# A change to a kernel

A Trainium2 kernel in raw Bass. Each change is traced through the code before it is run; then its result is given, and at the end why.

## The inputs

From the reference program:

~~~python
kernel_name = 'mk_lm_tower_d1_tok_ids256_r4_9adb26'
~~~

The reference program's inputs, by name, type and shape:

~~~text
x: int32 [32, 256]
L0_tok_a_n: float32 [50257, 64]
L0_tok_b_n: float32 [50257, 64]
L0_tok_rule_transform: float32 [100, 64, 64]
L0_tok_token_rules: int32 [50257]
L0_tok_proj_w: float32 [64, 64]
L0_tok_proj_b: float32 [64]
L0_attn_w_qkv: float32 [1536, 64]
L0_attn_w_out: float32 [64, 512]
L0_attn_b_out: float32 [64]
L0_ffn_Wg: float32 [64, 8]
L0_ffn_bg: float32 [8]
L0_ffn_W1: float32 [8, 64, 128]
L0_ffn_b1: float32 [8, 128]
L0_ffn_W2: float32 [8, 128, 64]
L0_ffn_b2: float32 [8, 64]
~~~

## The kernel

This version passes the check below. Parts that the changes do not touch are left out, as marked.

~~~python
from contextlib import ExitStack
import concourse.bass as bass
from concourse import mybir
from concourse.alu_op_type import AluOpType as ALU
F32, F16, BF16 = mybir.dt.float32, mybir.dt.float16, mybir.dt.bfloat16
I32, U32 = mybir.dt.int32, mybir.dt.uint32
ACT = mybir.ActivationFunctionType
AX = mybir.AxisListType
P = 128
EPS = 1e-5
PI = 3.141592653589793
ROUND = 12582912.0
RSQRT_SEED = 1597463007.0
NEWTON = 3
FAR = -1e30
# ... lines 16 to 27 stand in the diff
def program(nc, x, tables, rule_transform, token_rules, proj_w, proj_b, w_qkv, w_out, b_out,
            wg, bg, w1, b1, w2, b2, out):
    B, S = x.shape
    V, NR = token_rules.shape[0], rule_transform.shape[0]
    D = proj_w.shape[0]
    H = w_qkv.shape[0] // (3 * D)
    E, _, HID = w1.shape
    T = B * S
    TPS = S // P
    NC = T // P
    W = 32
    SLOTS = T // W + NR
    SPT = P // W
    NG = SLOTS // SPT
    assert SLOTS % SPT == 0
    NPOS = SLOTS * W
    GB = 8
    NB_FULL, NB_REST = NG // GB, NG % GB
    NBATCH = NB_FULL + (NB_REST > 0)
    QB = GB * SPT
    SPG = 2
    TG = SPG * TPS
    NGRP = B // SPG
    GT = TG * P
    RB = 4
    CPB = 5
    with ExitStack() as ctx:
        def sb(name, shape, dt):
            return ctx.enter_context(nc.sbuf_tensor(name, shape, dt))
        def sem(name):
            return ctx.enter_context(nc.semaphore(name))
        bank = [ctx.enter_context(nc.psum_tensor(f"bank{i}", [P, 512], F32)) for i in range(8)]
# ... lines 60 to 62 left out
        tile_iota = sb("tile_iota", [P, NG], BF16)
        freq = sb("freq", [P, D], F32)
        slot_iota = sb("slot_iota", [P, SLOTS], F32)
        expert_iota = sb("expert_iota", [P, E], F32)
        before = sb("before", [P, P], BF16)
# ... lines 68 to 71 left out
        eye_16 = sb("eye_16", [P, P], F16)
        eye_bf = sb("eye_bf", [P, P], BF16)
        center = sb("center", [D, D], F32)
        far = sb("far", [2 * E, E, HID], BF16)
        half_pi = sb("half_pi", [P, 1], F32)
        zeros = sb("zeros", [P, NR], F32)
        ids = sb("ids", [P, NC], I32)
        rules_i = sb("rules_i", [P, NC], I32)
# ... lines 80 to 82 left out
        rows = sb("rows", [P, NG * 2 * D], F32)
        has = rows[:, 0:NC * NR // 2].bitcast(BF16)
        run = rows[:, NC * NR // 2:(2 * NC + 1) * NR // 2].bitcast(BF16)
        has3 = has.rearrange("p (c r) -> p c r", r=NR)
        run3 = run.rearrange("p (c r) -> p c r", r=NR)
        trig_flat = sb("trig", [P, NG * 2 * D], F32)
        trig = trig_flat[:, :].rearrange("p (t a d) -> p t a d", a=2, d=D)
        tot_i = sb("tot_i", [P, NR], I32)
        tot_j = sb("tot_j", [P, NR], I32)
        slots_f = sb("slots_f", [P, NR], F32)
        slots_end = sb("slots_end", [P, NR], F32)
        start_i = sb("start_i", [P, NR], I32)
# ... lines 95 to 98 left out
        pos_i = sb("pos_i", [P, NC], I32)
        pos_t = sb("pos_t", [P, NC], I32)
        pos_p = sb("pos_p", [P, NC], F32)
        pos_g = sb("pos_g", [P, NC], F32)
        id_t = sb("id_t", [P, NC], I32)
# ... lines 104 to 107 left out
        is_tile = sb("is_tile", [P, NH, 2, NG], BF16)
        spos_f = sb("spos_f", [P, NG], F32)
        spos_i = sb("spos_i", [P, NG], I32)
        col_i = sb("col_i", [P, 1], I32)
        col_j = sb("col_j", [P, 1], I32)
# ... lines 113 to 116 left out
        slot_at = sb("slot_at", [1, NBATCH * QB], I32)
# ... lines 118 to 126 left out
        wkv_h = sb("wkv_h", [P, 2 * H * D], F16)
        wkv_l = sb("wkv_l", [P, 2 * H * D], F16)
# ... lines 129 to 137 left out
        w1_h = sb("w1_h", [P, E, HID], F16)
        w1_l = sb("w1_l", [P, E, HID], F16)
# ... lines 140 to 143 left out
        wg_3 = sb("wg_3", [P, 3, E], BF16)
        b2f = sb("b2f", [2 * E, D], F32)
        b2_r = sb("b2_r", [2 * E, D], F32)
        b2_3 = sb("b2_3", [2 * E, 3, D], BF16)
        bg_all = sb("bg_all", [P, E], F32)
        bo_all = sb("bo_all", [P, D], F32)
        taken = [0]
        def later(name, shape, dt):
            n = 1
            for k in shape[1:]:
# ... lines 154 to 180 stand in the diff
        xs = later("xs", [P, TG, H, D], F32)
        g_sb = later("g_sb", [D, SPG, H * D], F32)
        t_sb = later("t_sb", [P, H // 2, SPG, D], F32)
# ... lines 184 to 193 stand in the diff
        top_f = later("top_f", [P, TG, 2], F32)
# ... lines 195 to 201 stand in the diff
        ids_in, const_made = sem("ids_in"), sem("const_made")
        rules_in = [sem(f"rules_in{i}") for i in range(RB)]
        fold_in, qkv_in, wo_in, w1_in, w2_in, small_in = (
            sem(n) for n in ("fold_in", "qkv_in", "wo_in", "w1_in", "w2_in", "small_in"))
        cleared = sem("cleared")
# ... lines 207 to 226 left out
            sem(n) for n in ("feats_steps", "feats_ready", "feats_turned", "feats_t_ready"))
        slots_mapped, mapped_ready, mapped_out = (
            sem(n) for n in ("slots_mapped", "mapped_ready", "mapped_out"))
        h_in = [sem(f"h_in{i}") for i in range(NGRP)]
# ... lines 231 to 237 stand in the diff
        x2_turned, x2_t_ready = sem("x2_turned"), sem("x2_t_ready")
        gate_done, mask_turned, mask_t_ready = sem("gate_done"), sem("mask_turned"), sem("mask_t_ready")
        w1_done, gelu_ready, w2_done = sem("w1_done"), sem("gelu_ready"), sem("w2_done")
# ... lines 241 to 248 stand in the diff
        halves = 2 * TG
        block = ctx.enter_context(nc.Block())
        @block.sync
        def _(sp):
            sp.dma_start(ids[:, :].rearrange("p (b s) -> p b s", s=TPS),
                         x.rearrange("b (p s) -> p b s", s=TPS)).then_inc(ids_in, 16)
# ... lines 255 to 266 left out
            sp.wait_ge(cleared, 3)
# ... lines 268 to 270 left out
            sp.dma_start(bo_all[:, :], b_out.partition_broadcast(P)).then_inc(small_in, 16)
            posv = by_position[0:NB_FULL * QB * W, :].rearrange("(k q p) d -> k p q d", p=W, q=QB)
            with sp.Fori(0, NB_FULL) as k:
# ... lines 274 to 280 left out
            outv = out.rearrange("(g q) (p s) d -> g p q (s d)", q=SPG, s=TPS)
            with sp.Fori(0, NGRP) as g:
                sp.wait_ge(out_ready, g + 1)
                sp.dma_start(outv[g], outb[:, :, :].rearrange("p (q s) d -> p q (s d)", s=TPS)
                             ).then_inc(out_sent, 16)
            sp.wait_ge(out_sent, 16 * NGRP)
        @block.gpsimd
        def _(pool):
            c = Steps(pool, const_made)
# ... lines 290 to 302 left out
            c.then(pool.memset(far[:, :, :], 0.0))
            c.then(pool.affine_select(far[:, :, :], far[:, :, :], pattern=[[-1, E], [0, HID]],
                                      compare_op=ALU.not_equal, fill=FAR, base=0, channel_multiplier=1))
            for t, n, first in ((rule_iota, NR, 0), (part_iota, P, 0), (tile_iota, NG, 0), (freq, D, 1),
                                (slot_iota, SLOTS, 0), (expert_iota, E, 0)):
                c.then(pool.iota(t[:, :], pattern=[[1, n]], base=first, channel_multiplier=0,
                                 allow_small_or_imprecise_dtypes=True))
            assert c.n == CONSTS
# ... lines 311 to 317 left out
            for k in range(NBATCH):
                for t in range(k * GB, min(k * GB + GB, NG)):
                    pool.indirect_dma_start(rows[:, t * 2 * D:(t + 1) * 2 * D], None, tables,
# ... lines 321 to 325 left out
            pool.wait_ge(rows_in[NBATCH - 1], 16 * (NG - (NBATCH - 1) * GB))
# ... lines 327 to 329 left out
            for g in range(NGRP):
# ... lines 331 to 337 left out
            pool.wait_ge(h_in[NGRP - 1], 16 * TG)
            pool.sem_inc(h_arrived, 1)
        @block.scalar
        def _(act):
            act.wait_ge(wc_done, 1)
            act.activation(wc[:, 0:H, :], bank[4][0:D, :].rearrange("p (h d) -> p h d", d=D), ACT.Copy).then_inc(wc_ready, 1)
            act.activation(wc[:, H:2 * H, :], bank[5][0:D, :].rearrange("p (h d) -> p h d", d=D), ACT.Copy).then_inc(wc_ready, 1)
            act.wait_ge(wot_done, 1)
            act.activation(wo_t[:, :, :], bank[7][0:D, :].rearrange("p (h d) -> p h d", d=D), ACT.Copy).then_inc(wot_ready, 1)
# ... lines 347 to 349 left out
            for i in range(2):
                act.activation(p_t[:, :, i * D:(i + 1) * D],
                               bank[2][:, 0:H // 2 * D].rearrange("p (h d) -> p h d", d=D), ACT.Copy).then_inc(pq_ready, 1)
            act.activation(q_w[:, :, :], bank[3][0:D, :].rearrange("p (h d) -> p h d", d=D), ACT.Copy,
                           scale=1.0 / S).then_inc(pq_ready, 1)
            with act.Fori(0, FOLD_LOOPS) as k:
                for j in range(4):
                    act.wait_ge(folded_done, 4 * k + j + 1)
                    act.activation(fold[0:D + 1, bass.ds(FOLD * (4 * k + j), FOLD)], bank[j][0:D + 1, 0:FOLD],
                                   ACT.Copy).then_inc(folded, 1)
# ... lines 360 to 365 left out
            def batch_evac(k, tiles):
                wait_past(act, slots_mapped, 4 * k)
                for j in range(2):
                    n = min(max(tiles - 4 * j, 0), 4)
                    if n:
                        act.wait_ge(feats_turned, 2 * k + j + 1)
                        act.activation(feats_t[0:D + 1, 4 * j * P:(4 * j + n) * P], bank[4 + j][0:D + 1, 0:n * P],
                                       ACT.Copy).then_inc(feats_t_ready, 1)
                wait_past(act, mapped_out, 16 * k)
                for j in range(4):
                    n = min(max(tiles * SPT - 8 * j, 0), 8)
                    if n:
                        act.wait_ge(slots_mapped, 4 * k + j + 1)
                        ins = act.activation(mapped[:, 8 * j * D:(8 * j + n) * D], bank[j][0:W, 0:n * D], ACT.Copy)
                ins.then_inc(mapped_ready, 1)
            batch_evac(0, GB)
            with act.Fori(1, NB_FULL) as k:
# ... lines 383 to 392 stand in the diff
                act.activation(sq[:, j % 4, :], bank[j % 2][:, :], ACT.Square).then_inc(sq_ready, 1)
            def g_evac(g):
                for s in range(SPG):
                    act.wait_ge(g_done, SPG * g + s + 1)
                    act.activation(g_sb[:, s, :], bank[2 + s][0:D, :], ACT.Copy).then_inc(g_ready, 1)
            def t_evac(g):
                wait_past(act, m_done, g)
                for s in range(SPG):
# ... lines 401 to 414 stand in the diff
                wait_past(act, w2_done, E * g + e - 1)
                act.activation(hid[:, e % 2, :], bank[4 + e % 2][:, :], ACT.Gelu, bias=b1t[:, e:e + 1],
                               scale=scale_dn[:, 2 * H + e:2 * H + e + 1]).then_inc(gelu_ready, 1)
            def y_evac(g):
# ... lines 419 to 455 stand in the diff
            pe.wait_ge(cleared, 4)
            pe.wait_ge(qkv_in, 16)
            for i in range(2):
                ins = pe.matmul(bank[4 + i][0:D, :], center[:, :],
# ... lines 460 to 487 left out
            with pe.Fori(1, FOLD_LOOPS) as k:
# ... lines 489 to 511 left out
            for c in range(NC):
                pe.wait_ge(cols_ready, 3 * c + 3)
                pe.matmul(bank[6][:, 0:2 * NG], is_part[:, c % NH, :],
# ... lines 515 to 542 left out
            pe.wait_ge(cleared, 8)
            batch(0, GB)
            with pe.Fori(1, NB_FULL) as k:
# ... lines 546 to 550 left out
            def x1_turn(g):
                pe.wait_ge(ln1_steps, LN_STEPS * (g + 1))
                wait_past(pe, sq_ready, halves * g)
                for t in range(TG):
# ... lines 555 to 575 stand in the diff
            def times_q(g):
                for s in range(SPG):
                    pe.wait_ge(g_ready, SPG * g + s + 1)
                    pe.sem_inc(pe_waited, 1)
                    for h in range(H):
                        ins = pe.matmul(bank[2 + s][h % 2 * D:(h % 2 + 1) * D, h // 2 * D:(h // 2 + 1) * D],
                                        g_sb[:, s, h * D:(h + 1) * D], q_w[:, h, :], start=True, stop=True)
                    ins.then_inc(t_done, 1)
            def p_times(g):
                pe.wait_ge(t_ready, SPG * (g + 1))
                for h in range(H // 2):
# ... lines 587 to 612 stand in the diff
                pe.wait_ge(mask_steps, MASK_STEPS * (g + 1))
                for t in range(TG):
# ... lines 615 to 687 stand in the diff
            dve.memset(ones_f[:, :], 1.0).then_inc(cleared, 1)
            dve.memset(b2f[:, :], 0.0).then_inc(cleared, 1)
            dve.memset(run3[:, 0, :], 0.0).then_inc(cleared, 1)
            dve.memset(zeros[:, :], 0.0).then_inc(cleared, 1)
            dve.memset(half_pi[:, :], PI / 2).then_inc(cleared, 1)
            dve.memset(feats[:, :, D:D + 1], 1.0).then_inc(cleared, 1)
            dve.memset(feats_t[D:P, :], 0.0).then_inc(cleared, 1)
            dve.memset(fold[D:P, :], 0.0).then_inc(cleared, 1)
            dve.memset(slot_at[:, :], 0).then_inc(cleared, 1)
            dve.wait_ge(cleared, 10)
            s = Steps(dve, prep_steps)
            dve.wait_ge(wc_ready, 2)
            t3 = wtmp[0:D, :].rearrange("p (g d) -> p g d", d=D)
            s.then(dve.tensor_tensor(t3, wc[:, :, :], wc[:, :, :], ALU.mult))
            s.then(dve.tensor_reduce(fro[:, 0:2 * H], t3, AX.X, ALU.add))
            dve.wait_ge(w1_in, 32)
            t3 = wtmp[0:D, :].rearrange("p (e h) -> p e h", h=HID)
            s.then(dve.tensor_tensor(t3, w1f[0:D, :, :], w1f[0:D, :, :], ALU.mult))
            dve.tensor_reduce(fro[:, 2 * H:2 * H + E], t3, AX.X, ALU.add).then_inc(fro_ready, 1)
            dve.wait_ge(fro_done, 1)
            dve.tensor_scalar(fro_all[:, :], bank[6][:, 0:2 * H + E], 1e-20, None, ALU.add).then_inc(fro_copied, 1)
            dve.wait_ge(root_ready, 1)
            s.then(dve.reciprocal(scale_up[:, :], fro_root[:, :]))
            s.then(dve.tensor_scalar(scale_up[:, :], scale_up[:, :], 1024.0, None, ALU.mult))
            s.then(dve.reciprocal(scale_dn[:, :], scale_up[:, :]))
            s.then(dve.tensor_scalar(inv_c2[:, :], scale_dn[:, 0:2 * H], 1.0 / D, None, ALU.mult))
            s.then(dve.tensor_tensor(inv_c2[:, :], inv_c2[:, :], scale_dn[:, 0:2 * H], ALU.mult))
            dve.wait_ge(wt_done, 1)
            for i in range(2):
                ins = dve.tensor_tensor(wtmp[:, i * H * D:(i + 1) * H * D].rearrange("p (h d) -> p h d", d=D),
                                        bank[i][:, :].rearrange("p (h d) -> p h d", d=D),
                                        scale_up[:, i * H:(i + 1) * H].unsqueeze(2).broadcast_to([P, H, D]), ALU.mult)
# ... lines 720 to 723 left out
            s.then(dve.tensor_tensor(w1f[:, :, :], w1f[:, :, :],
                                     scale_up[:, 2 * H:2 * H + E].unsqueeze(2).broadcast_to([P, E, HID]), ALU.mult))
            s.then(dve.tensor_copy(w1_h[:, :, :], w1f[:, :, :]))
            s.then(dve.tensor_tensor(w1_l[:, :, :], w1f[:, :, :], w1_h[:, :, :], ALU.subtract))
            dve.wait_ge(small_in, 16 * 6)
            for full, rest, parts in ((wgf, wg_r, wg_3), (b2f, b2_r, b2_3)):
                s.then(dve.tensor_copy(parts[:, 0, :], full[:, :]))
                s.then(dve.tensor_tensor(rest[:, :], full[:, :], parts[:, 0, :], ALU.subtract))
# ... lines 732 to 736 left out
            s = Steps(dve, sort_steps)
            dve.wait_ge(const_made, CONSTS)
            s.then(dve.tensor_scalar(id_t[:, :], ids[:, :], 8, None, ALU.logical_shift_right))
# ... lines 740 to 743 left out
            for b in range(RB):
                dve.wait_ge(rules_in[b], 16 * n)
                s.then(dve.tensor_copy(rules_bf[:, b * n:(b + 1) * n], rules_i[:, b * n:(b + 1) * n]))
                s.then(dve.tensor_tensor(has3[:, b * n:(b + 1) * n, :],
                                         rules_bf[:, b * n:(b + 1) * n].unsqueeze(2).broadcast_to([P, n, NR]),
                                         rule_iota[:, :].unsqueeze(1).broadcast_to([P, n, NR]), ALU.is_equal))
                for c in range(b * n, (b + 1) * n):
                    ins = dve.tensor_tensor(run3[:, c + 1, :], run3[:, c, :], has3[:, c, :], ALU.add)
# ... lines 752 to 757 left out
            s.then(dve.tensor_tensor_scan(slots_end[:, :], slots_f[:, :], zeros[:, :], 0.0, ALU.add, ALU.add))
            s.then(dve.tensor_tensor(tot_j[:, :], slots_end[:, :], slots_f[:, :], ALU.subtract))
            s.then(dve.tensor_scalar(start_i[:, :], tot_j[:, :], 1, None, ALU.logical_shift_right))
            s.then(dve.tensor_scalar(start_a[:, :], start_i[:, :], 2.0 * W / P, None, ALU.mult))
            s.then(dve.tensor_scalar(start_i[:, :], tot_j[:, :], 1, None, ALU.bitwise_and))
            dve.tensor_scalar(start_b[:, :], start_i[:, :], float(W) / P, None, ALU.mult).then_inc(starts_ready, 1)
            s.then(dve.tensor_copy(col_i[0:NR, :], bank[1][0:NR, 0:1]))
            s.then(dve.tensor_scalar(col_j[0:NR, :], col_i[0:NR, :], float(W - 1), None, ALU.add))
            s.then(dve.tensor_scalar(col_i[0:NR, :], col_j[0:NR, :], 5, None, ALU.logical_shift_right))
# ... lines 767 to 772 left out
            s.then(dve.tensor_scalar(slot_f[:, 0:SLOTS], bank[1][0:1, 0:SLOTS], float(NR - 1), float(D),
                                     ALU.min, ALU.mult))
            dve.tensor_copy(slot_at[:, 0:SLOTS], slot_f[:, 0:SLOTS]).then_inc(slots_ready, 1)
            for k in range(RANK_BANKS):
                c0, c1 = k * CPB, min(k * CPB + CPB, NC)
                dve.wait_ge(ranks_done, k + 1)
                s.then(dve.tensor_tensor(ranked[:, 0:(c1 - c0) * NR], bank[2 + k % 4][:, 0:(c1 - c0) * NR],
                                         has[:, c0 * NR:c1 * NR], ALU.mult))
                dve.tensor_reduce(pos_f[:, c0:c1], ranked[:, 0:(c1 - c0) * NR].rearrange("p (c r) -> p c r", r=NR),
                                  AX.X, ALU.add).then_inc(ranks_used, 1)
# ... lines 783 to 787 left out
            s.then(dve.tensor_scalar(pos_t[:, :], pos_i[:, :], 7, None, ALU.logical_shift_right))
            s.then(dve.tensor_copy(pos_g[:, :], pos_t[:, :]))
            for c in range(NC):
# ... lines 791 to 794 left out
                dve.tensor_scalar(is_tile[:, c % NH, 0, :], tile_iota[:, :], pos_g[:, c:c + 1], id_hi[:, c:c + 1],
                                  ALU.is_equal, ALU.mult).then_inc(cols_ready, 1)
                dve.tensor_scalar(is_tile[:, c % NH, 1, :], tile_iota[:, :], pos_g[:, c:c + 1], id_lo[:, c:c + 1],
                                  ALU.is_equal, ALU.mult).then_inc(cols_ready, 1)
            dve.wait_ge(cols_used, NC)
            s.then(dve.tensor_copy(spos_f[:, :], bank[6][:, NG:2 * NG]))
            s.then(dve.scalar_tensor_tensor(spos_f[:, :], bank[6][:, 0:NG], 256.0, spos_f[:, :], ALU.mult, ALU.add))
            dve.tensor_copy(spos_i[:, :], spos_f[:, :]).then_inc(sorted_ready, 1)
            lo, hi = trig[:, :, 0, :], trig[:, :, 1, :]
            s.then(dve.tensor_tensor(lo, spos_f[:, :].unsqueeze(2).broadcast_to([P, NG, D]),
                                     freq[:, :].unsqueeze(1).broadcast_to([P, NG, D]), ALU.mult))
            s.then(dve.tensor_scalar(hi, lo, 1.0 / V, ROUND, ALU.mult, ALU.add))
            s.then(dve.tensor_scalar(hi, hi, ROUND, float(V), ALU.subtract, ALU.mult))
            dve.tensor_tensor(hi, lo, hi, ALU.subtract).then_inc(angles_ready, 1)
            dve.wait_ge(trig_ready, 3)
            def features(k, tiles):
                dve.wait_ge(rows_arrived, k + 1)
                wait_past(dve, feats_turned, 2 * k)
                r = rows[:, bass.ds(k * GB * 2 * D, tiles * 2 * D)]
                dve.tensor_tensor(r, r, trig[:, bass.ds(k * GB, tiles), :, :].rearrange("p t a d -> p (t a d)"), ALU.mult
# ... lines 815 to 817 left out
                dve.tensor_tensor(feats[:, 0:tiles, 0:D], r4[:, :, 0, :], r4[:, :, 1, :], ALU.add
                                  ).then_inc(feats_ready, 1)
            features(0, GB)
            with dve.Fori(1, NB_FULL) as k:
# ... lines 822 to 873 stand in the diff
                dve.wait_ge(m_done, g + 1)
                wait_past(dve, attn_done, g)
                s.then(dve.tensor_copy(m_f[:, :], bank[2][:, 0:SPG * D]))
                s.then(dve.tensor_copy(m_3[:, 0, :], m_f[:, :]))
                s.then(dve.tensor_tensor(m_r[:, :], m_f[:, :], m_3[:, 0, :], ALU.subtract))
# ... lines 879 to 900 stand in the diff
                wait_past(dve, mask_turned, g)
# ... lines 902 to 948 stand in the diff
RANK_BANKS = 13
def kernel(**inputs):
    import numpy as np
# ... lines 952 to 961 left out
    for name, a in laid.items():
        a = np.ascontiguousarray(a)
        arrays[f"in_{name}"] = a
        args.append(nc.dram_tensor(f"in_{name}", a.shape, mybir.dt.from_np(a.dtype), kind="ExternalInput").ap())
    shape = (*laid["x"].shape, laid["L0_tok_proj_w"].shape[0])
    out = nc.dram_tensor("out_0", shape, F32, kind="ExternalOutput").ap()
# ... lines 968 to 970 left out
~~~

## The check

Each version is built for the chip and then run in the instruction-level simulator with its race detector on. The run must end, and the outputs must be finite and agree with the reference within bounds. A version can fail by a data race, a semaphore race, a deadlock, NaN or inf, wrong values, a read of memory that it has not written, or a refusal by the build. The simulator fills memory that was never written with NaN and refuses most reads of bytes that still belong to an earlier tile.

## Change 1, to the kernel above

~~~diff
--- before.py
+++ after.py
@@ -16,12 +16,16 @@
 class Steps:
     def __init__(self, eng, sem, base=0):
         self.eng, self.sem, self.base, self.n = eng, sem, base, 0
-    def then(self, ins, alone=None):
+    def go(self, ins):
         ins.then_inc(self.sem, 1)
         self.n += 1
+    def sync(self, alone=None):
         self.eng.wait_ge(self.sem, self.base + self.n)
         if alone is not None:
             self.eng.sem_inc(alone, 1)
+    def then(self, ins, alone=None):
+        self.go(ins)
+        self.sync(alone)
 def wait_past(eng, sem, value):
     if not isinstance(value, int) or value > 0:
         eng.wait_ge(sem, value)
@@ -154,27 +158,30 @@
                 n *= k
             words = n * (2 if dt in (F16, BF16) else 4) // 4
             assert words * 4 == n * (2 if dt in (F16, BF16) else 4)
-            v = trig_flat[0:shape[0], taken[0]:taken[0] + words]
+            if taken[0] < NG * 2 * D < taken[0] + words:
+                taken[0] = NG * 2 * D
+            o = taken[0] % (NG * 2 * D)
+            v = (trig_flat if taken[0] < NG * 2 * D else rows)[0:shape[0], o:o + words]
             taken[0] += words
-            assert taken[0] <= NG * 2 * D, name
+            assert taken[0] <= 2 * NG * 2 * D, name
             v = v if dt == F32 else v.bitcast(dt)
             if len(shape) == 2:
                 return v
             names = ["a", "b", "c"][:len(shape) - 1]
             return v.rearrange(f"p ({' '.join(names)}) -> p {' '.join(names)}",
                                **dict(zip(names[1:], shape[2:])))
-        cen = later("cen", [P, TG, D], F32)
-        lsq = later("lsq", [P, TG, D], F32)
-        lsum = later("lsum", [P, TG], F32)
-        lssq = later("lssq", [P, TG], F32)
-        nt_u = later("nt_u", [P, TG * 2 * H], F32)
-        nt_i = later("nt_i", [P, TG * 2 * H], I32)
-        nt_y = later("nt_y", [P, TG * 2 * H], F32)
-        nt_t = later("nt_t", [P, TG * 2 * H], F32)
-        x1 = later("x1", [P, TG, D], F32)
+        NT = TG * (2 * H + 2)
+        NT1, NT2 = TG * 2 * H, TG * (2 * H + 1)
+        lsq = later("lsq", [P, 2, TG, D], F32)
+        lsum = later("lsum", [P, 2, TG], F32)
+        lssq = later("lssq", [P, 2, TG], F32)
+        nt_u = later("nt_u", [P, NT], F32)
+        nt_i = later("nt_i", [P, NT], I32)
+        nt_y = later("nt_y", [P, NT], F32)
+        nt_t = later("nt_t", [P, NT], F32)
+        x1 = [later(f"x1_{p}", [P, TG, D], F32) for p in range(2)]
         x1_16 = later("x1_16", [P, TG, 2, D], F16)
-        x1_t = later("x1_t", [P, GT], F16)
-        x1_ta = later("x1_ta", [P, GT], F16)
+        x1_t = [later(f"x1_t{p}", [P, GT], F16) for p in range(2)]
         sq = later("sq", [P, 4, 512], F32)
         ssq = later("ssq", [P, TG, 2 * H], F32)
         ksv = later("ksv", [P, TG, H], F32)
@@ -184,10 +191,10 @@
         m_f = later("m_f", [P, SPG * D], F32)
         m_r = later("m_r", [P, SPG * D], F32)
         m_3 = later("m_3", [P, 3, SPG * D], BF16)
-        h2 = later("h2", [P, TG, D], F32)
+        h2 = [later(f"h2_{p}", [P, TG, D], F32) for p in range(2)]
         x2 = later("x2", [P, TG, D], F32)
         x2_16 = later("x2_16", [P, TG, 2, D], F16)
-        x2_t = later("x2_t", [P, GT], F16)
+        x2_t = [later(f"x2_t{p}", [P, GT], F16) for p in range(2)]
         score = later("score", [P, TG, E], F32)
         top = later("top", [P, TG, 8], F32)
         top_at = later("top_at", [P, TG, 8], U32)
@@ -195,7 +202,7 @@
         is0 = later("is0", [P, TG, E], F32)
         is1 = later("is1", [P, TG, E], F32)
         mask = later("mask", [P, TG, 2, E], BF16)
-        mask_t = later("mask_t", [2 * E, GT], BF16)
+        mask_t = [later(f"mask_t{p}", [2 * E, GT], BF16) for p in range(2)]
         hid = later("hid", [P, 2, GT], F32)
         y_t = later("y_t", [D, GT], F32)
         outb = later("outb", [P, TG, D], F32)
@@ -231,7 +238,7 @@
         h_arrived = sem("h_arrived")
         ln1_steps, kvn_steps, ln2_steps, mask_steps, m_steps, h2_steps = (
             sem(n) for n in ("ln1_steps", "kvn_steps", "ln2_steps", "mask_steps", "m_steps", "h2_steps"))
-        x1_turned, x1_t_ready, x1_kept = sem("x1_turned"), sem("x1_t_ready"), sem("x1_kept")
+        x1_turned, x1_t_ready, rs_steps = sem("x1_turned"), sem("x1_t_ready"), sem("rs_steps")
         kv_done, sq_ready, sums_ready = sem("kv_done"), sem("sq_ready"), sem("sums_ready")
         xs_ready, g_done, g_ready = sem("xs_ready"), sem("g_done"), sem("g_ready")
         t_done, t_ready, m_done, attn_done = sem("t_done"), sem("t_ready"), sem("m_done"), sem("attn_done")
@@ -241,8 +248,9 @@
         y_t_ready, back_done, out_ready, out_sent = (
             sem(n) for n in ("y_t_ready", "back_done", "out_ready", "out_sent"))
         pe_waited, dve_waited = sem("pe_waited"), sem("dve_waited")
-        LN_STEPS = 5 + 2 + 3 * NEWTON + 3
-        KVN_STEPS = 2 + 2 + 3 * NEWTON + 1
+        LN_STEPS = 5 + 3
+        KVN_STEPS = 2 + 1
+        RS_STEPS = 2 + 3 * NEWTON
         MASK_STEPS = 3 + 2 * TG + 3
         M_STEPS = 5
         H2_STEPS = 2
@@ -383,10 +391,10 @@
                 batch_evac(k, GB)
             if NB_REST:
                 batch_evac(NB_FULL, NB_REST)
-            def x1_evac(g):
+            def x1_evac(g, par):
                 act.wait_ge(x1_turned, g + 1)
-                wait_past(act, kv_done, halves * g)
-                act.activation(x1_t[:, :], bank[1][:, :].bitcast(F16)[:, 0:GT], ACT.Copy).then_inc(x1_t_ready, 1)
+                wait_past(act, attn_done, g - 1)
+                act.activation(x1_t[par][:, :], bank[1][:, :].bitcast(F16)[:, 0:GT], ACT.Copy).then_inc(x1_t_ready, 1)
             def square(g, j):
                 act.wait_ge(kv_done, halves * g + j + 1)
                 wait_past(act, sums_ready, halves * g + j - 3)
@@ -401,14 +409,14 @@
                     act.wait_ge(t_done, SPG * g + s + 1)
                     act.activation(t_sb[:, :, s, :], bank[2 + s][:, 0:H // 2 * D].rearrange("p (h d) -> p h d", d=D),
                                    ACT.Copy).then_inc(t_ready, 1)
-            def x2_evac(g):
+            def x2_evac(g, par):
                 act.wait_ge(x2_turned, g + 1)
-                wait_past(act, w1_done, E * g)
-                act.activation(x2_t[:, :], bank[7][:, :].bitcast(F16)[:, 0:GT], ACT.Copy).then_inc(x2_t_ready, 1)
-            def mask_evac(g):
+                wait_past(act, w1_done, E * (g - 1))
+                act.activation(x2_t[par][:, :], bank[7][:, :].bitcast(F16)[:, 0:GT], ACT.Copy).then_inc(x2_t_ready, 1)
+            def mask_evac(g, par):
                 act.wait_ge(mask_turned, g + 1)
-                wait_past(act, back_done, g)
-                act.activation(mask_t[:, :], bank[7][0:2 * E, :].bitcast(BF16)[:, 0:GT], ACT.Copy
+                wait_past(act, back_done, g - 1)
+                act.activation(mask_t[par][:, :], bank[7][0:2 * E, :].bitcast(BF16)[:, 0:GT], ACT.Copy
                                ).then_inc(mask_t_ready, 1)
             def gelu(g, e):
                 act.wait_ge(w1_done, E * g + e + 1)
@@ -419,37 +427,50 @@
                 act.wait_ge(w2_done, E * g + E)
                 wait_past(act, back_done, g)
                 act.activation(y_t[:, :], bank[6][0:D, :], ACT.Copy).then_inc(y_t_ready, 1)
-            def step(i, att, ffn, more):
-                for j in range(halves):
-                    if att:
-                        square(i, j)
-                    if ffn and j == 3:
-                        x2_evac(i - 1)
+            def step(i, par, att, mid, ffn, more):
+                if att:
+                    square(i, 0)
+                    square(i, 1)
+                if mid:
+                    t_evac(i - 1)
+                if att:
+                    square(i, 2)
+                    square(i, 3)
+                    square(i, 4)
                 if ffn:
-                    mask_evac(i - 1)
-                    for e in range(4):
-                        gelu(i - 1, e)
+                    gelu(i - 2, 0)
+                if att:
+                    square(i, 5)
+                if ffn:
+                    gelu(i - 2, 1)
+                if att:
+                    square(i, 6)
+                    square(i, 7)
+                if ffn:
+                    for e in range(2, 6):
+                        gelu(i - 2, e)
                 if att:
                     g_evac(i)
+                if mid:
+                    x2_evac(i - 1, 1 - par)
                 if ffn:
-                    gelu(i - 1, 4)
-                    gelu(i - 1, 5)
-                if att:
-                    t_evac(i)
+                    gelu(i - 2, 6)
+                if more:
+                    x1_evac(i + 1, 1 - par)
                 if ffn:
-                    gelu(i - 1, 6)
-                    gelu(i - 1, 7)
-                if more:
-                    x1_evac(i + 1)
+                    gelu(i - 2, 7)
+                if mid:
+                    mask_evac(i - 1, 1 - par)
                 if ffn:
-                    y_evac(i - 1)
-            x1_evac(0)
-            step(0, True, False, True)
-            step(1, True, True, True)
-            with act.Fori(2, NGRP - 1) as i:
-                step(i, True, True, True)
-            step(NGRP - 1, True, True, False)
-            step(NGRP, False, True, False)
+                    y_evac(i - 2)
+            x1_evac(0, 0)
+            for i in range(4):
+                step(i, i % 2, True, i > 0, i > 1, True)
+            with act.Fori(2, NGRP // 2 - 1) as k:
+                step(2 * k, 0, True, True, True, True)
+                step(2 * k + 1, 1, True, True, True, True)
+            for i in range(NGRP - 2, NGRP + 2):
+                step(i, i % 2, i < NGRP, i < NGRP + 1, True, i + 1 < NGRP)
         @block.tensor
         def _(pe):
             pe.wait_ge(const_made, CONSTS)
@@ -555,21 +576,21 @@
                     ins = pe.transpose(bank[1][:, :].bitcast(F16)[:, t * P:(t + 1) * P],
                                        x1_16[:, t, :, :].rearrange("p a d -> p (a d)"), eye_16[:, :])
                 ins.then_inc(x1_turned, 1)
-            def kv(g, j):
+            def kv(g, par, j):
                 if j == 0:
                     pe.wait_ge(x1_t_ready, g + 1)
                 wait_past(pe, sq_ready, halves * g + j - 1)
                 cols = slice(j % 2 * H * D, (j % 2 + 1) * H * D)
-                lhs = x1_t[:, j // 2 * P:(j // 2 + 1) * P]
+                lhs = x1_t[par][:, j // 2 * P:(j // 2 + 1) * P]
                 pe.matmul(bank[j % 2][:, :], lhs, wkv_h[:, cols], start=True, stop=False)
                 pe.matmul(bank[j % 2][:, :], lhs, wkv_l[:, cols], start=False, stop=True).then_inc(kv_done, 1)
-            def gram(g):
+            def gram(g, par):
                 wait_past(pe, m_steps, M_STEPS * g)
                 wait_past(pe, h2_steps, H2_STEPS * g)
                 for s in range(SPG):
                     for t in range(TPS):
                         pe.wait_ge(xs_ready, TG * g + s * TPS + t + 1)
-                        ins = pe.matmul(bank[2 + s][0:D, :], x1[:, s * TPS + t, :],
+                        ins = pe.matmul(bank[2 + s][0:D, :], x1[par][:, s * TPS + t, :],
                                         xs[:, s * TPS + t, :, :].rearrange("p h d -> p (h d)"),
                                         start=(t == 0), stop=(t == TPS - 1))
                     ins.then_inc(g_done, 1)
@@ -587,26 +608,25 @@
                     ins = pe.matmul(bank[2][:, 0:SPG * D], p_t[:, h, :], t_sb[:, h, :, :].rearrange("p s d -> p (s d)"),
                                     start=(h == 0), stop=(h == H // 2 - 1))
                 ins.then_inc(m_done, 1)
-            def attend(g):
+            def attend(g, par):
                 pe.wait_ge(m_steps, M_STEPS * (g + 1))
-                pe.wait_ge(x1_kept, g + 1)
                 for t in range(TG):
                     for part in range(3):
-                        ins = pe.matmul(bank[3][:, t * D:(t + 1) * D], x1_ta[:, t * P:(t + 1) * P],
+                        ins = pe.matmul(bank[3][:, t * D:(t + 1) * D], x1_t[par][:, t * P:(t + 1) * P],
                                         m_3[:, part, t // TPS * D:(t // TPS + 1) * D], start=(part == 0), stop=(part == 2))
                 ins.then_inc(attn_done, 1)
             def x2_turn(g):
                 pe.wait_ge(ln2_steps, LN_STEPS * (g + 1))
-                wait_past(pe, out_ready, g)
+                wait_past(pe, out_ready, g - 1)
                 for t in range(TG):
                     ins = pe.transpose(bank[7][:, :].bitcast(F16)[:, t * P:(t + 1) * P],
                                        x2_16[:, t, :, :].rearrange("p a d -> p (a d)"), eye_16[:, :])
                 ins.then_inc(x2_turned, 1)
-            def gate(g):
+            def gate(g, par):
                 pe.wait_ge(x2_t_ready, g + 1)
                 for t in range(TG):
                     for part in range(3):
-                        ins = pe.matmul(bank[7][:, t * E:(t + 1) * E], x2_t[:, t * P:(t + 1) * P], wg_3[:, part, :],
+                        ins = pe.matmul(bank[7][:, t * E:(t + 1) * E], x2_t[par][:, t * P:(t + 1) * P], wg_3[:, part, :],
                                         start=(part == 0), stop=(part == 2))
                 ins.then_inc(gate_done, 1)
             def mask_turn(g):
@@ -615,73 +635,82 @@
                     ins = pe.transpose(bank[7][0:2 * E, :].bitcast(BF16)[:, t * P:(t + 1) * P],
                                        mask[:, t, :, :].rearrange("p a e -> p (a e)"), eye_bf[:, :])
                 ins.then_inc(mask_turned, 1)
-            def up(g, e):
+            def up(g, par, e):
                 if e == 0:
                     pe.wait_ge(mask_t_ready, g + 1)
                 wait_past(pe, gelu_ready, E * g + e - 1)
                 o = bank[4 + e % 2][:, :]
-                pe.matmul(o, w1_h[:, e, :], x2_t[:, :], start=True, stop=False)
-                pe.matmul(o, w1_l[:, e, :], x2_t[:, :], start=False, stop=False)
-                pe.matmul(o, far[:, e, :], mask_t[:, :], start=False, stop=True).then_inc(w1_done, 1)
+                pe.matmul(o, w1_h[:, e, :], x2_t[par][:, :], start=True, stop=False)
+                pe.matmul(o, w1_l[:, e, :], x2_t[par][:, :], start=False, stop=False)
+                pe.matmul(o, far[:, e, :], mask_t[par][:, :], start=False, stop=True).then_inc(w1_done, 1)
             def down(g, e):
                 pe.wait_ge(gelu_ready, E * g + e + 1)
                 if e == 0:
                     wait_past(pe, y_t_ready, g)
                 pe.matmul(bank[6][0:D, :], w2f[:, e, :], hid[:, e % 2, :], start=(e == 0), stop=(e == E - 1)
                           ).then_inc(w2_done, 1)
-            def back(g):
+            def back(g, par, masks):
                 pe.wait_ge(y_t_ready, g + 1)
+                pe.wait_ge(mask_t_ready, masks)
                 for t in range(TG):
                     o = bank[7][:, t * D:(t + 1) * D]
                     pe.matmul(o, y_t[:, t * P:(t + 1) * P], eye_f[0:D, 0:D], start=True, stop=False)
                     for part in range(3):
-                        ins = pe.matmul(o, mask_t[:, t * P:(t + 1) * P], b2_3[:, part, :], start=False,
+                        ins = pe.matmul(o, mask_t[par][:, t * P:(t + 1) * P], b2_3[:, part, :], start=False,
                                         stop=(part == 2))
                 ins.then_inc(back_done, 1)
-            def step(i, att, ffn, more):
-                for j in range(halves):
+            def step(i, par, att, mid, ffn, more):
+                def kvs(*js):
                     if att:
-                        kv(i, j)
-                    if ffn and j == 3:
-                        x2_turn(i - 1)
-                    if ffn and j == 5:
-                        gate(i - 1)
-                if ffn:
-                    mask_turn(i - 1)
-                    up(i - 1, 0)
-                    for e in range(1, 4):
-                        up(i - 1, e)
-                        down(i - 1, e - 1)
+                        for j in js:
+                            kv(i, par, j)
+                def expert(e):
+                    if ffn:
+                        up(i - 2, par, e)
+                        if e:
+                            down(i - 2, e - 1)
+                kvs(0, 1)
+                if mid:
+                    times_q(i - 1)
+                kvs(2, 3)
+                expert(0)
+                kvs(4)
+                if mid:
+                    p_times(i - 1)
+                kvs(5)
+                expert(1)
+                kvs(6, 7)
+                expert(2)
+                if mid:
+                    attend(i - 1, 1 - par)
+                expert(3)
+                expert(4)
+                expert(5)
                 if att:
-                    gram(i)
-                if ffn:
-                    for e in range(4, 6):
-                        up(i - 1, e)
-                        down(i - 1, e - 1)
-                if att:
-                    times_q(i)
-                if ffn:
-                    for e in range(6, 8):
-                        up(i - 1, e)
-                        down(i - 1, e - 1)
-                if att:
-                    p_times(i)
+                    gram(i, par)
+                if mid:
+                    x2_turn(i - 1)
+                expert(6)
                 if more:
                     x1_turn(i + 1)
+                if mid:
+                    gate(i - 1, 1 - par)
+                expert(7)
+                if mid:
+                    mask_turn(i - 1)
                 if ffn:
-                    down(i - 1, 7)
-                    back(i - 1)
-                if att:
-                    attend(i)
+                    down(i - 2, 7)
+                    back(i - 2, par, i if mid else NGRP)
             pe.wait_ge(weights_ready, 1)
             pe.wait_ge(mapped_ready, NBATCH)
             x1_turn(0)
-            step(0, True, False, True)
-            step(1, True, True, True)
-            with pe.Fori(2, NGRP - 1) as i:
-                step(i, True, True, True)
-            step(NGRP - 1, True, True, False)
-            step(NGRP, False, True, False)
+            for i in range(4):
+                step(i, i % 2, True, i > 0, i > 1, True)
+            with pe.Fori(2, NGRP // 2 - 1) as k:
+                step(2 * k, 0, True, True, True, True)
+                step(2 * k + 1, 1, True, True, True, True)
+            for i in range(NGRP - 2, NGRP + 2):
+                step(i, i % 2, i < NGRP, i < NGRP + 1, True, i + 1 < NGRP)
         @block.vector
         def _(dve):
             dve.memset(ones_bf[:, :], 1.0).then_inc(cleared, 1)
@@ -822,52 +851,60 @@
                 features(k, GB)
             if NB_REST:
                 features(NB_FULL, NB_REST)
-            def rsqrt(s, n):
-                u, i, y, t = nt_u[:, 0:n], nt_i[:, 0:n], nt_y[:, 0:n], nt_t[:, 0:n]
-                s.then(dve.tensor_scalar(i, u.bitcast(I32), 1, None, ALU.logical_shift_right))
-                s.then(dve.tensor_scalar(y.bitcast(I32), i, -1.0, RSQRT_SEED, ALU.mult, ALU.add))
+            def rsqrt(i):
+                s = Steps(dve, rs_steps, RS_STEPS * i)
+                u, n, y, t = nt_u[:, :], nt_i[:, :], nt_y[:, :], nt_t[:, :]
+                s.then(dve.tensor_scalar(n, u.bitcast(I32), 1, None, ALU.logical_shift_right))
+                s.then(dve.tensor_scalar(y.bitcast(I32), n, -1.0, RSQRT_SEED, ALU.mult, ALU.add))
                 for _ in range(NEWTON):
                     s.then(dve.tensor_tensor(t, y, y, ALU.mult))
                     s.then(dve.scalar_tensor_tensor(t, t, -0.5, u, ALU.mult, ALU.mult))
                     s.then(dve.scalar_tensor_tensor(y, t, 1.5, y, ALU.add, ALU.mult))
-            def layernorm(s, h, full, halves16):
-                s.then(dve.tensor_reduce(lsum[:, :], h, AX.X, ALU.add))
-                s.then(dve.scalar_tensor_tensor(cen[:, :, :], lsum[:, :].unsqueeze(2).broadcast_to([P, TG, D]),
+                assert s.n == RS_STEPS
+            def center_ops(s, h, which, full, col):
+                s.then(dve.tensor_reduce(lsum[:, which, :], h, AX.X, ALU.add))
+                s.then(dve.scalar_tensor_tensor(full, lsum[:, which, :].unsqueeze(2).broadcast_to([P, TG, D]),
                                                 -1.0 / D, h, ALU.mult, ALU.add))
-                s.then(dve.tensor_tensor(lsq[:, :, :], cen[:, :, :], cen[:, :, :], ALU.mult))
-                s.then(dve.tensor_reduce(lssq[:, :], lsq[:, :, :], AX.X, ALU.add))
-                s.then(dve.tensor_scalar(nt_u[:, 0:TG], lssq[:, :], 1.0 / D, EPS, ALU.mult, ALU.add))
-                rsqrt(s, TG)
-                s.then(dve.tensor_tensor(full, cen[:, :, :], nt_y[:, 0:TG].unsqueeze(2).broadcast_to([P, TG, D]),
+                s.then(dve.tensor_tensor(lsq[:, which, :, :], full, full, ALU.mult))
+                s.then(dve.tensor_reduce(lssq[:, which, :], lsq[:, which, :, :], AX.X, ALU.add))
+                s.then(dve.tensor_scalar(nt_u[:, col:col + TG], lssq[:, which, :], 1.0 / D, EPS, ALU.mult, ALU.add))
+                assert s.n == 5
+            def normal_ops(s, full, halves16, col):
+                s.n = 5
+                s.then(dve.tensor_tensor(full, full, nt_y[:, col:col + TG].unsqueeze(2).broadcast_to([P, TG, D]),
                                          ALU.mult))
                 s.then(dve.tensor_copy(halves16[:, :, 0, :], full))
                 s.then(dve.tensor_tensor(halves16[:, :, 1, :], full, halves16[:, :, 0, :], ALU.subtract))
                 assert s.n == LN_STEPS
             def h_of(g):
                 return h_all[:, bass.ds(TG * g, TG), :]
-            def ln1(g):
+            def ln1_center(g, par):
                 dve.wait_ge(h_arrived, g + 1)
-                wait_past(dve, g_done, SPG * g)
+                wait_past(dve, g_done, SPG * (g - 1))
+                center_ops(Steps(dve, ln1_steps, LN_STEPS * g), h_of(g), 0, x1[par], NT1)
+            def ln1_normal(g, par):
                 wait_past(dve, x1_turned, g)
-                layernorm(Steps(dve, ln1_steps, LN_STEPS * g), h_of(g), x1[:, :, :], x1_16)
+                normal_ops(Steps(dve, ln1_steps, LN_STEPS * g), x1[par], x1_16, NT1)
             def sums(g, j):
                 dve.wait_ge(sq_ready, halves * g + j + 1)
                 dve.tensor_reduce(ssq[:, j // 2, j % 2 * H:(j % 2 + 1) * H],
                                   sq[:, j % 4, :].rearrange("p (h d) -> p h d", d=D), AX.X, ALU.add
                                   ).then_inc(sums_ready, 1)
-            def scale_x(g):
+            def kv_norms(g):
                 s = Steps(dve, kvn_steps, KVN_STEPS * g)
                 dve.wait_ge(sums_ready, halves * (g + 1))
-                u = nt_u[:, :].rearrange("p (t k) -> p t k", k=2 * H)
+                u = nt_u[:, 0:NT1].rearrange("p (t k) -> p t k", k=2 * H)
                 s.then(dve.tensor_tensor(u, ssq[:, :, :], inv_c2[:, :].unsqueeze(1).broadcast_to([P, TG, 2 * H]), ALU.mult))
-                s.then(dve.tensor_scalar(nt_u[:, :], nt_u[:, :], EPS, None, ALU.add))
-                rsqrt(s, TG * 2 * H)
-                y = nt_y[:, :].rearrange("p (t a h) -> p t a h", a=2, h=H)
+                s.then(dve.tensor_scalar(nt_u[:, 0:NT1], nt_u[:, 0:NT1], EPS, None, ALU.add))
+            def scale_x(g, par):
+                s = Steps(dve, kvn_steps, KVN_STEPS * g)
+                s.n = 2
+                y = nt_y[:, 0:NT1].rearrange("p (t a h) -> p t a h", a=2, h=H)
                 s.then(dve.tensor_tensor(ksv[:, :, :], y[:, :, 0, :], y[:, :, 1, :], ALU.mult))
                 assert s.n == KVN_STEPS
                 wait_past(dve, g_done, SPG * g)
                 for t in range(TG):
-                    dve.tensor_tensor(xs[:, t, :, :], x1[:, t, :].unsqueeze(1).broadcast_to([P, H, D]),
+                    dve.tensor_tensor(xs[:, t, :, :], x1[par][:, t, :].unsqueeze(1).broadcast_to([P, H, D]),
                                       ksv[:, t, :].unsqueeze(2).broadcast_to([P, H, D]), ALU.mult).then_inc(xs_ready, 1)
             def split_m(g):
                 s = Steps(dve, m_steps, M_STEPS * g)
@@ -879,22 +916,20 @@
                 s.then(dve.tensor_copy(m_3[:, 1, :], m_r[:, :]))
                 s.then(dve.tensor_tensor(m_3[:, 2, :], m_r[:, :], m_3[:, 1, :], ALU.subtract))
                 assert s.n == M_STEPS
-            def keep_x1(g):
-                dve.wait_ge(x1_t_ready, g + 1)
-                wait_past(dve, attn_done, g)
-                dve.tensor_copy(x1_ta[:, :], x1_t[:, :]).then_inc(x1_kept, 1)
-            def add_attention(g):
+            def add_attention(g, par):
                 s = Steps(dve, h2_steps, H2_STEPS * g)
-                wait_past(dve, out_ready, g)
+                wait_past(dve, out_ready, g - 1)
                 dve.wait_ge(attn_done, g + 1)
-                s.then(dve.tensor_tensor(h2[:, :, :], bank[3][:, 0:TG * D].rearrange("p (t d) -> p t d", d=D), h_of(g),
+                s.then(dve.tensor_tensor(h2[par], bank[3][:, 0:TG * D].rearrange("p (t d) -> p t d", d=D), h_of(g),
                                          ALU.add))
-                s.then(dve.tensor_tensor(h2[:, :, :], h2[:, :, :], bo_all[:, :].unsqueeze(1).broadcast_to([P, TG, D]),
+                s.then(dve.tensor_tensor(h2[par], h2[par], bo_all[:, :].unsqueeze(1).broadcast_to([P, TG, D]),
                                          ALU.add))
                 assert s.n == H2_STEPS
-            def ln2(g):
+            def ln2_center(g, par):
+                center_ops(Steps(dve, ln2_steps, LN_STEPS * g), h2[par], 1, x2[:, :, :], NT2)
+            def ln2_normal(g):
                 wait_past(dve, x2_turned, g)
-                layernorm(Steps(dve, ln2_steps, LN_STEPS * g), h2[:, :, :], x2[:, :, :], x2_16)
+                normal_ops(Steps(dve, ln2_steps, LN_STEPS * g), x2[:, :, :], x2_16, NT2)
             def choose(g):
                 s = Steps(dve, mask_steps, MASK_STEPS * g)
                 dve.wait_ge(gate_done, g + 1)
@@ -902,47 +937,63 @@
                 s.then(dve.tensor_tensor(score[:, :, :], bank[7][:, 0:TG * E].rearrange("p (t e) -> p t e", e=E),
                                          bg_all[:, :].unsqueeze(1).broadcast_to([P, TG, E]), ALU.add), alone=dve_waited)
                 for t in range(TG):
-                    s.then(dve.max(top[:, t, :], score[:, t, :]), alone=dve_waited)
-                    s.then(dve.max_index(top_at[:, t, :], top[:, t, :], score[:, t, :]), alone=dve_waited)
+                    s.go(dve.max(top[:, t, :], score[:, t, :]))
+                s.sync(alone=dve_waited)
+                for t in range(TG):
+                    s.go(dve.max_index(top_at[:, t, :], top[:, t, :], score[:, t, :]))
+                s.sync()
                 s.then(dve.tensor_copy(top_f[:, :, :], top_at[:, :, 0:2]))
                 for n, one in enumerate((is0, is1)):
-                    s.then(dve.tensor_tensor(one[:, :, :], expert_iota[:, :].unsqueeze(1).broadcast_to([P, TG, E]),
+                    s.go(dve.tensor_tensor(one[:, :, :], expert_iota[:, :].unsqueeze(1).broadcast_to([P, TG, E]),
                                              top_f[:, :, n:n + 1].broadcast_to([P, TG, E]), ALU.is_equal))
+                s.sync()
                 s.then(dve.tensor_tensor(mask[:, :, 1, :], is0[:, :, :], is1[:, :, :], ALU.add))
                 s.then(dve.tensor_scalar(mask[:, :, 0, :], mask[:, :, 1, :], -1.0, 1.0, ALU.mult, ALU.add))
                 assert s.n == MASK_STEPS
-            def finish(g):
+            def finish(g, par):
                 dve.wait_ge(back_done, g + 1)
                 wait_past(dve, out_sent, 16 * g)
-                dve.tensor_tensor(outb[:, :, :], bank[7][:, 0:TG * D].rearrange("p (t d) -> p t d", d=D), h2[:, :, :],
+                dve.tensor_tensor(outb[:, :, :], bank[7][:, 0:TG * D].rearrange("p (t d) -> p t d", d=D), h2[par],
                                   ALU.add).then_inc(out_ready, 1)
-            def step(i, att, ffn, more):
+            def step(i, par, att, mid, ffn, more):
                 if att:
-                    keep_x1(i)
+                    for j in range(4):
+                        sums(i, j)
+                if mid:
+                    split_m(i - 1)
+                if att:
+                    for j in range(4, halves):
+                        sums(i, j)
+                    kv_norms(i)
+                if more:
+                    ln1_center(i + 1, 1 - par)
+                if mid:
+                    add_attention(i - 1, 1 - par)
+                    ln2_center(i - 1, 1 - par)
+                if att or mid:
+                    rsqrt(i + 1)
+                if att:
+                    scale_x(i, par)
+                if mid:
+                    ln2_normal(i - 1)
+                if more:
+                    ln1_normal(i + 1, 1 - par)
+                if mid:
+                    choose(i - 1)
                 if ffn:
-                    ln2(i - 1)
-                for j in range(halves):
-                    if att:
-                        sums(i, j)
-                    if ffn and j == 5:
-                        choose(i - 1)
-                if att:
-                    scale_x(i)
-                if more:
-                    ln1(i + 1)
-                if att:
-                    split_m(i)
-                if ffn:
-                    finish(i - 1)
-                if att:
-                    add_attention(i)
-            ln1(0)
-            step(0, True, False, True)
-            step(1, True, True, True)
-            with dve.Fori(2, NGRP - 1) as i:
-                step(i, True, True, True)
-            step(NGRP - 1, True, True, False)
-            step(NGRP, False, True, False)
+                    finish(i - 2, par)
+            dve.memset(nt_u[:, :], 1.0).then_inc(cleared, 1)
+            dve.wait_ge(cleared, 11)
+            ln1_center(0, 0)
+            rsqrt(0)
+            ln1_normal(0, 0)
+            for i in range(4):
+                step(i, i % 2, True, i > 0, i > 1, True)
+            with dve.Fori(2, NGRP // 2 - 1) as k:
+                step(2 * k, 0, True, True, True, True)
+                step(2 * k + 1, 1, True, True, True, True)
+            for i in range(NGRP - 2, NGRP + 2):
+                step(i, i % 2, i < NGRP, i < NGRP + 1, True, i + 1 < NGRP)
 CONSTS = 4 + 6 + 2 + 2 + 6
 FOLD = 400
 FOLD_LOOPS = 4
~~~

### Trace

1. Hunks in order.
- `Steps`: `then` is split into `go` and `sync`.
- `later`: may spill from `trig_flat` into `rows`.
- Buffers: `cen` and `x1_ta` go; `x1`, `x1_t`, `h2`, `x2_t`, `mask_t` become pairs; `nt_*` hold `NT` columns.
- Semaphores: `x1_kept` becomes `rs_steps`; the step constants change.
- ACT, PE and DVE: a three-stage schedule. Step i runs kv/gram of i, times_q to mask of i-1, experts and back of i-2.
- DVE: one shared `rsqrt` per step, a `memset` of `nt_u`, and a batched `choose`.

2. Sizes. `halves` is 8 by the `j` counts and TG = 4; H·D = 512 with D = 64, H = 8, E = 8. FOLD × 16 = 6400 gives NR = 100, and RANK_BANKS 13 at CPB 5 is consistent with NC = 64. Then SLOTS = 356, NG = 89, NGRP = 16, and each arena is 89·128 = 11392 words.
Running total: lsq/lsum/lssq 528, nt 816, x1 1328, x1_16 1584, x1_t 2096, sq 4144, ssq/ksv 4240, xs 6288, g_sb 7312, t_sb 7824, m_* 8272, h2 8784, x2 and x2_16 9296, x2_t 9808, score to mask 10008, mask_t 10520. `hid` needs 1024, and 11544 > 11392, so it starts at rows offset 0; `y_t` and `outb` follow, ending at 13184 ≤ 22784. No buffer straddles the arenas.

3. Can `hid` in `rows` overwrite gathered rows still needed? DVE waits `rows_arrived` before using them. PE passes `mapped_ready, NBATCH` only after the feature batches have been turned and mapped. The first `gelu` is in step 2, behind `w1_done` from that PE stream. `y_t` and `outb` come later still. Closed.

4. Does `memset(nt_u)` clobber `trig`? It is on DVE after `features`. The multiply that reads `trig` precedes the add; the lines between them are omitted. The last printed add reads only the product in `rows`. ACT's trig writes were waited by `trig_ready, 3`. The counter: the listed memsets reach 10, this one makes 11, matching `wait_ge(cleared, 11)`; other waits at 3, 4 and 8 stay satisfied.

5. Are `nt_u` columns defined at every `rsqrt`? Columns 0:64 are KV, 64:68 ln1, 68:72 ln2. `rsqrt(0)` has ln1 data and ones elsewhere; step 0 has ones for ln2; the tail has stale positive values. Bases: `rsqrt(0)`, then i+1 for steps 0..16, skipped in 17, so RS_STEPS (11) per call with no gap. LN is 5 + 3 = 8, and `normal_ops` resumes at 5. KVN is 2 + 1. Each dependent operation is waited.

6. `choose`: 1 + 4 + 4 + 1 + 2 + 1 + 1 = 14 = 3 + 8 + 3. The four maxima write separate `top[:, t, :]`; `sync` waits for all four before the index operations, with the `alone` increment kept before them. The two masks are likewise independent, and waited before their sum.

7. Can the first trips deadlock? Step 0: PE kv 0..7 and then gram wait for ACT squares and DVE `scale_x`. DVE does sums, `kv_norms`, `ln1_center(1)`, `rsqrt(1)`, `scale_x(0)`; none needs gram(0). `x1_turn(1)` follows `ln1_normal(1)`. Step 1 adds times_q(0), t_evac, p_times, split_m, attend, add_attention, x2, gate, mask. `split_m(0)` stands before sums 4..7, but square 7 needs only sums 0..3 and p_times stands before kv5. No cycle.

8. Middle trip i = 4, experts of group 2. PE `up 0` stands after kv3 and its `mask_t_ready >= 3` was met in step 3. ACT has square 4 before gelu 0; kv4 follows `up 0` without needing gelu 0. kv7 needs eight-times-four plus 6 squares, so square 5, which stands before gelu 1. `down 4` in expert 5 needs gelu 4, before ACT's g_evac. Gram(4) needs scale_x(4), behind add_attention(3), whose attend(3) already stands earlier on PE.
Then x2_turn(3), with `out_ready >= 2`: finish(1) ran in step 3. `down 5` needs gelu 5, before g_evac. x1_turn(5), gate(3), then `down 6` needs gelu 6, which follows g_evac(4) and x2_evac(3). ACT x1_evac(5) needs x1_turn(5), placed before expert 7, and gelu 7 follows. Mask_turn(3), mask_evac(3), down 7, y_evac(2), back(2), finish(2): orders agree.

9. Reuse of pairs at i = 4. `x1_t[1]` is written by x1_evac(5) after `attn_done >= 4`, so attend(3) has read it. `x2_t[1]` by x2_evac(3) after `w1_done >= 16`, so group 1 is finished; its gate is earlier on PE. `mask_t[1]` by mask_evac(3) after `back_done >= 2`, covering back(1). `x1[1]` by ln1_center(5) after `g_done >= 8`, covering gram(3). `h2[1]` by add_attention(3) after `out_ready >= 2`, covering finish(1). `x2` is single but used only on DVE, each step waited.

10. PSUM. Bank 1: x1_turn(5) waits all 40 squares, kv(5,1) follows x1_evac. Bank 2: times_q waits g_evac, p_times waits both t_evacs, gram waits split_m. Bank 3: attend follows `t_ready` transitively, gram waits `h2_steps`. Bank 7 is the suspicious one: could back(2) overwrite mask transposes not yet copied? `pe.wait_ge(mask_t_ready, masks)` with masks = 4 means mask_evac(3) has finished. The next x2_turn(4) waits `out_ready >= 3`, so finish(2) has read. Bank 6: `down 0` waits `y_t_ready`. The Trainium skill says matmuls complete in program order, which closes the PE-internal pairs.

11. Last trips. Fori k = 2..6 covers steps 4..13; static 0..3 and 14..17. Parity matches 2k and 2k+1. Step 15 has `more` false. Step 16 does mid of 15 and experts of 14, masks 16. Step 17 does experts of 15 with masks = NGRP = 16, already reached. `out_ready` ends at 16, as SP expects. Negative waits are skipped by `wait_past` for integers.

12. Removed waits: `x1_kept` guarded `x1_ta`; attend now reads `x1_t[par]`, ready since kv(g,0) waited `x1_t_ready`, and held by the `attn_done` wait. Index shapes of list elements all match their operands.

13. Weighing: no printed line gives a fault. The riskiest new access is back writing bank 7 between groups, closed by the `mask_t_ready` wait; next is the spill into `rows`, closed by `mapped_ready`. The forecast is a pass, with residual risk in the omitted feature lines before the `nt_u` memset.

Verdict before the run: it passes the check (chance of passing: 85 in 100).

### Result

The version failed with a data race.

~~~text
PsumBankConflict: PSUM bank conflict (core 0): PE WRITE(bank7) and the earlier DVE READ(bank7) both use PSUM bank 7, partitions 0-31, and nothing orders them: the earlier instruction is DVE instruction #1429 and engine PE is only synchronized with DVE instructions through #1428.
Prior Instruction I-6244 : DVE TensorTensor wait:S[out_sent]>=224 out=[dt.float32@rows_set+1536:[[11392, 128], [1, 256]]] in=[dt.float32@bank7_set:[[512, 128], [1, 256]], dt.float32@trig_set+8272:[[11392, 128], [1, 256]]] op=AluOpType.add  update:S[out_ready]++1
Current Instruction I-4230 :  PE Matmult wait:S[mask_t_ready]>=16 out=[dt.float32@bank7_set:[[512, 128], [1, 64]]] in=[dt.float32@eye_f_set:[[128, 64], [1, 64]], dt.float32@rows_set+1024:[[11392, 64], [1, 128]]] start_tensor_calc=True stop_tensor_calc=False tile_size=(64, 128) tile_position=(0, 0) 
~~~

## Trying a fix

The message's read is `finish(14)`: its `out_sent` wait is 224 = 16·14, and its increment takes `out_ready` to 15. The write is the first matmul of `back(15)`, with `masks` = NGRP = 16. DVE issues `finish(14)` last in step 16; PE issues `back(15)` in step 17. In steps 3 to 16, `x2_turn(i - 1)` waits for `out_ready` of at least i - 2 before `back(i - 2)` reuses bank 7. Step 17 has `mid` False, so no `x2_turn` runs, and `mask_t_ready` >= 16 was already met in step 16. Changing that wait from `g` to `g - 1` and adding the drain step left `back(15)` without the wait for 15. `back(g)` itself must wait for `finish(g - 1)`: that covers each trip and leaves the earlier overlap of `x2_turn` as it stands.

~~~diff
--- before.py
+++ after.py
@@ -651,4 +651,5 @@
                           ).then_inc(w2_done, 1)
             def back(g, par, masks):
+                wait_past(pe, out_ready, g)
                 pe.wait_ge(y_t_ready, g + 1)
                 pe.wait_ge(mask_t_ready, masks)
~~~

`back(15)` now waits for `out_ready` >= 15, hence for the read of `finish(14)`. In earlier steps the same count was already required by `x2_turn`, so no new dependency arises there. `finish(14)` needs only `back(14)` and `out_sent` >= 224, neither behind `back(15)`, so no cycle forms. Banks 2 and 3 keep their waits in step 16. The remaining risk is a numerical or later fault that the race stopped from showing. Chance of passing: 91 in 100.

The patched version passed the check.

The pass confirms that `wait_past(pe, out_ready, g)` in `back` cures the race; the patched version was not run on a chip. For `back(15)` it adds only the missing order; in steps 3 to 16 it repeats a count that PE already awaited. The three-stage schedule stays whole. No other printed bank 7 write needs mending. The wait in `x2_turn` had to become `g - 1`: in the new step, `back(g - 1)` comes after it.

## Why change 1 failed

The rule is that two engines on one PSUM bank and quadrant need ordering; it comes from the message and the Trainium skill's PSUM page. Before the change, PE's `step` gated `x2_turn` and `back` by the same flag, `ffn`, so each `back(g)` with g above 0 had `wait_past(pe, out_ready, g)` in front of it.

The chip does not arbitrate, so an overlap raises an error and can corrupt data, and an earlier write spoils output 14. The experts of group 15 stand in between, but none of them waits for `finish(14)` (not run on a chip).

The trace in hindsight. Step 10 went wrong. It closed bank 7 with "The next x2_turn(4) waits `out_ready >= 3`, so finish(2) has read", true of a middle step and never tried where no next `x2_turn` exists. Step 11 then reached the place: "Step 17 does experts of 15 with masks = NGRP = 16, already reached". It took an already met wait as harmless, without asking what then orders `back(15)` after `finish(14)`.

The printed code showed it: the PE `step` calls `x2_turn` only under `if mid:`, and `step(i, i % 2, i < NGRP, i < NGRP + 1, True, i + 1 < NGRP)` makes `mid` false at 17. Step 13's "no printed line gives a fault" falls with it, and so does its claim that the `mask_t_ready` wait closes `back` writing bank 7: that wait orders `back(15)` after ACT's `mask_evac(15)`, not after DVE's `finish(14)`.

To carry over. When a software pipeline gains a stage, walk each drain step with its flags false. For every PSUM bank or other buffer reused there, check that some wait which still runs in that step orders the last reader before the next writer, directly or through other engines.
